# DLRM tower: gram operand packed to 27 slots, compares split in halves, and first-tile set-up reordered across PE, DVE and ACT

A Trainium2 kernel in raw Bass, reviewed for correctness before it was run.

## The reference

~~~python
import numpy as np
import jax
import jax.numpy as jnp
def _softmax(x, axis=-1):
    return jax.nn.softmax(x, axis=axis)
def _gelu(x):
    return jax.nn.gelu(x, approximate=True)
def _silu(x):
    return jax.nn.silu(x)
def _sigmoid(x):
    return jax.nn.sigmoid(x)
def _layernorm(x, axis=-1, eps=1e-05):
    m = jnp.mean(x, axis=axis, keepdims=True)
    v = jnp.var(x, axis=axis, keepdims=True)
    return (x - m) / jnp.sqrt(v + eps)
def _scatter_add(tgt, idx, src, axis=0):
    return tgt.at[idx].add(src)
def _segment_sum(src, seg, n):
    return jax.ops.segment_sum(src, seg, n)
kernel_name = 'mk_dlrm_tower_d1_rec_r8_52d903'
def setup_inputs(seed: int=0):
    np.random.seed(seed)
    _w = jnp.asarray
    def _rec_inputs():
        import jax
        import jax.numpy as jnp
        _tk = jax.random.key(seed)
        ids = jnp.stack([jax.random.randint(jax.random.fold_in(_tk, 200 + f), (512,), 0, v, jnp.int32) for f, v in enumerate([12500, 12500, 1250, 12500, 12500, 125000, 1000, 1000, 1000, 12500, 12500, 1250, 1000, 1000, 12500, 1250, 12500, 12500, 1250, 1000, 1000, 1000, 1000, 1000, 1000, 1000])], axis=1)
        tbl_0 = 0.05 * jax.random.normal(jax.random.fold_in(_tk, 500 + 0), (12500, 128), jnp.float32)
        tbl_1 = 0.05 * jax.random.normal(jax.random.fold_in(_tk, 500 + 1), (12500, 128), jnp.float32)
        tbl_2 = 0.05 * jax.random.normal(jax.random.fold_in(_tk, 500 + 2), (1250, 128), jnp.float32)
        tbl_3 = 0.05 * jax.random.normal(jax.random.fold_in(_tk, 500 + 3), (12500, 128), jnp.float32)
        tbl_4 = 0.05 * jax.random.normal(jax.random.fold_in(_tk, 500 + 4), (12500, 128), jnp.float32)
        tbl_5 = 0.05 * jax.random.normal(jax.random.fold_in(_tk, 500 + 5), (125000, 128), jnp.float32)
        tbl_6 = 0.05 * jax.random.normal(jax.random.fold_in(_tk, 500 + 6), (1000, 128), jnp.float32)
        tbl_7 = 0.05 * jax.random.normal(jax.random.fold_in(_tk, 500 + 7), (1000, 128), jnp.float32)
        tbl_8 = 0.05 * jax.random.normal(jax.random.fold_in(_tk, 500 + 8), (1000, 128), jnp.float32)
        tbl_9 = 0.05 * jax.random.normal(jax.random.fold_in(_tk, 500 + 9), (12500, 128), jnp.float32)
        tbl_10 = 0.05 * jax.random.normal(jax.random.fold_in(_tk, 500 + 10), (12500, 128), jnp.float32)
        tbl_11 = 0.05 * jax.random.normal(jax.random.fold_in(_tk, 500 + 11), (1250, 128), jnp.float32)
        tbl_12 = 0.05 * jax.random.normal(jax.random.fold_in(_tk, 500 + 12), (1000, 128), jnp.float32)
        tbl_13 = 0.05 * jax.random.normal(jax.random.fold_in(_tk, 500 + 13), (1000, 128), jnp.float32)
        tbl_14 = 0.05 * jax.random.normal(jax.random.fold_in(_tk, 500 + 14), (12500, 128), jnp.float32)
        tbl_15 = 0.05 * jax.random.normal(jax.random.fold_in(_tk, 500 + 15), (1250, 128), jnp.float32)
        tbl_16 = 0.05 * jax.random.normal(jax.random.fold_in(_tk, 500 + 16), (12500, 128), jnp.float32)
        tbl_17 = 0.05 * jax.random.normal(jax.random.fold_in(_tk, 500 + 17), (12500, 128), jnp.float32)
        tbl_18 = 0.05 * jax.random.normal(jax.random.fold_in(_tk, 500 + 18), (1250, 128), jnp.float32)
        tbl_19 = 0.05 * jax.random.normal(jax.random.fold_in(_tk, 500 + 19), (1000, 128), jnp.float32)
        tbl_20 = 0.05 * jax.random.normal(jax.random.fold_in(_tk, 500 + 20), (1000, 128), jnp.float32)
        tbl_21 = 0.05 * jax.random.normal(jax.random.fold_in(_tk, 500 + 21), (1000, 128), jnp.float32)
        tbl_22 = 0.05 * jax.random.normal(jax.random.fold_in(_tk, 500 + 22), (1000, 128), jnp.float32)
        tbl_23 = 0.05 * jax.random.normal(jax.random.fold_in(_tk, 500 + 23), (1000, 128), jnp.float32)
        tbl_24 = 0.05 * jax.random.normal(jax.random.fold_in(_tk, 500 + 24), (1000, 128), jnp.float32)
        tbl_25 = 0.05 * jax.random.normal(jax.random.fold_in(_tk, 500 + 25), (1000, 128), jnp.float32)
        _rk = jax.random.fold_in(_tk, 7)
        r_dense_features = -0.000292821 + 1.00034 * jax.random.normal(jax.random.fold_in(_rk, 101), (512, 128), jnp.float32)
        W_top1 = 0.0405887 * jax.random.normal(jax.random.fold_in(_tk, 801), (607, 512), jnp.float32)
        W_top2 = 0.0441942 * jax.random.normal(jax.random.fold_in(_tk, 802), (512, 256), jnp.float32)
        W_top3 = 0.0625 * jax.random.normal(jax.random.fold_in(_tk, 803), (256, 1), jnp.float32)
        b_top1 = jnp.zeros((512,), jnp.float32)
        b_top2 = jnp.zeros((256,), jnp.float32)
        return (r_dense_features, ids, tbl_0, tbl_1, tbl_2, tbl_3, tbl_4, tbl_5, tbl_6, tbl_7, tbl_8, tbl_9, tbl_10, tbl_11, tbl_12, tbl_13, tbl_14, tbl_15, tbl_16, tbl_17, tbl_18, tbl_19, tbl_20, tbl_21, tbl_22, tbl_23, tbl_24, tbl_25, W_top1, b_top1, W_top2, b_top2, W_top3)
    r_dense_features, ids, tbl_0, tbl_1, tbl_2, tbl_3, tbl_4, tbl_5, tbl_6, tbl_7, tbl_8, tbl_9, tbl_10, tbl_11, tbl_12, tbl_13, tbl_14, tbl_15, tbl_16, tbl_17, tbl_18, tbl_19, tbl_20, tbl_21, tbl_22, tbl_23, tbl_24, tbl_25, W_top1, b_top1, W_top2, b_top2, W_top3 = _rec_inputs()
    def _L0_rec_setup():
        import jax, jax.numpy as jnp
        import numpy as np
        F = 26
        _TRIU_I, _TRIU_J = np.triu_indices(F + 1, k=1)
        key = jax.random.key(seed)
        k1, k2 = jax.random.split(key)
        B, D = (4096, 128)
        dense_features = jax.random.normal(k1, (B, D), dtype=jnp.float32)
        sparse_features = jax.random.normal(k2, (B, F, D), dtype=jnp.float32)
        return {'dense_features': dense_features, 'sparse_features': sparse_features}
    _L0_rec_all = _L0_rec_setup()
    _L0_rec_in = {k: v for k, v in _L0_rec_all.items() if k in ()}
    del _L0_rec_all
    return {'r_dense_features': r_dense_features, 'ids': ids, 'tbl_0': tbl_0, 'tbl_1': tbl_1, 'tbl_2': tbl_2, 'tbl_3': tbl_3, 'tbl_4': tbl_4, 'tbl_5': tbl_5, 'tbl_6': tbl_6, 'tbl_7': tbl_7, 'tbl_8': tbl_8, 'tbl_9': tbl_9, 'tbl_10': tbl_10, 'tbl_11': tbl_11, 'tbl_12': tbl_12, 'tbl_13': tbl_13, 'tbl_14': tbl_14, 'tbl_15': tbl_15, 'tbl_16': tbl_16, 'tbl_17': tbl_17, 'tbl_18': tbl_18, 'tbl_19': tbl_19, 'tbl_20': tbl_20, 'tbl_21': tbl_21, 'tbl_22': tbl_22, 'tbl_23': tbl_23, 'tbl_24': tbl_24, 'tbl_25': tbl_25, 'W_top1': W_top1, 'b_top1': b_top1, 'W_top2': W_top2, 'b_top2': b_top2, 'W_top3': W_top3}
def reference(r_dense_features, ids, tbl_0, tbl_1, tbl_2, tbl_3, tbl_4, tbl_5, tbl_6, tbl_7, tbl_8, tbl_9, tbl_10, tbl_11, tbl_12, tbl_13, tbl_14, tbl_15, tbl_16, tbl_17, tbl_18, tbl_19, tbl_20, tbl_21, tbl_22, tbl_23, tbl_24, tbl_25, W_top1, b_top1, W_top2, b_top2, W_top3):
    import jax
    import jax.numpy as jnp
    def _L0_rec_ref(dense_features, sparse_features):
        import jax, jax.numpy as jnp
        import numpy as np
        F = 26
        _TRIU_I, _TRIU_J = np.triu_indices(F + 1, k=1)
        combined = jnp.concatenate([dense_features[:, None, :], sparse_features], axis=1)
        interactions = jnp.einsum('bfd,bgd->bfg', combined, combined)
        interactions_flat = interactions[:, _TRIU_I, _TRIU_J]
        return jnp.concatenate([dense_features, interactions_flat], axis=1)
    e = jnp.stack([tbl_0[ids[:, 0]], tbl_1[ids[:, 1]], tbl_2[ids[:, 2]], tbl_3[ids[:, 3]], tbl_4[ids[:, 4]], tbl_5[ids[:, 5]], tbl_6[ids[:, 6]], tbl_7[ids[:, 7]], tbl_8[ids[:, 8]], tbl_9[ids[:, 9]], tbl_10[ids[:, 10]], tbl_11[ids[:, 11]], tbl_12[ids[:, 12]], tbl_13[ids[:, 13]], tbl_14[ids[:, 14]], tbl_15[ids[:, 15]], tbl_16[ids[:, 16]], tbl_17[ids[:, 17]], tbl_18[ids[:, 18]], tbl_19[ids[:, 19]], tbl_20[ids[:, 20]], tbl_21[ids[:, 21]], tbl_22[ids[:, 22]], tbl_23[ids[:, 23]], tbl_24[ids[:, 24]], tbl_25[ids[:, 25]]], axis=1)
    z = _L0_rec_ref(r_dense_features, e)
    z = z.reshape(z.shape[0], -1)
    h = jnp.concatenate([z, r_dense_features], axis=1)
    h = jnp.maximum(h @ W_top1 + b_top1, 0.0)
    h = jnp.maximum(h @ W_top2 + b_top2, 0.0)
    y = h @ W_top3
    return y
_drawn_inputs = setup_inputs
def setup_inputs(seed=0):
    import zlib
    import numpy as np
    out = dict(_drawn_inputs(seed))
    spreads = {'b_top1': (0.0, 0.1), 'b_top2': (0.0, 0.1)}
    factors = {}
    for name, (base, spread) in spreads.items():
        noise = np.random.default_rng([zlib.crc32(name.encode()), seed]).standard_normal(out[name].shape)
        drawn = base * np.exp(spread * noise) if base else spread * noise
        out[name] = jnp.asarray(drawn.astype(out[name].dtype))
    for name, factor in factors.items():
        out[name] = (out[name] * factor).astype(out[name].dtype)
    return out
~~~

## The kernel before

This version passed the check below.

~~~python
import concourse.bass as bass
from concourse import mybir
from contextlib import ExitStack
P = 128
NF = 26
D = 128
BATCH = 512
TILES = BATCH // P
SLOTS = NF + 1
ROWS = 32
QUADS = 4
HALF = (SLOTS - 1) // 2
Z_CHUNKS = 3
Z_RUNS = SLOTS // Z_CHUNKS
Z_ROWS = Z_RUNS * HALF
WRAP = SLOTS + HALF
H1, H2 = 512, 256
M1, M2 = H1 // P, H2 // P
OH_TABLES = 7
G_TABLES = NF - OH_TABLES
DENSE_SLOT = G_TABLES
OH_SLOT = G_TABLES + 1
VOCAB = 1000
CH = 8
VP = VOCAB // CH
ACT_COMPARES = (1, 4, 6)
DVE_COMPARES = (0, 2, 3, 5)
OH_BUFFERS = 3
GROUPS = [(0, 4), (4, 8), (8, 12), (12, 15), (15, 18), (18, 20)]
NG = len(GROUPS)
assert GROUPS[-1][1] == OH_SLOT
def dlrm_tower(nc, dense, ids_p, ids_t, tables, w1_pairs, w1_dense, b1, w2, b2, w3, out):
    f32, bf16, i32, u32 = mybir.dt.float32, mybir.dt.bfloat16, mybir.dt.int32, mybir.dt.uint32
    ALU, ACT = mybir.AluOpType, mybir.ActivationFunctionType
    with ExitStack() as ctx:
        def sb(name, shape, dt=f32):
            return ctx.enter_context(nc.sbuf_tensor(name, shape, dt))
        def bank(name, cols=512):
            return ctx.enter_context(nc.psum_tensor(name, [P, cols], f32))
        def sem(name):
            return ctx.enter_context(nc.semaphore(name))
        def sems(name, n):
            return [sem(f"{name}{i}") for i in range(n)]
        ident = sb("ident", [P, P])
        row_id = sb("row_id", [P, CH])
        neg_row_id = sb("neg_row_id", [P, CH])
        ids_sb = sb("ids_sb", [P, TILES, NF], i32)
        ids_bc = sb("ids_bc", [P, OH_TABLES, BATCH], i32)
        tab = sb("tab", [P, OH_TABLES, CH, D])
        rest = sb("rest", [P, OH_TABLES, CH, D])
        part2 = sb("part2", [P, OH_TABLES, CH, D], bf16)
        onehot = sb("onehot", [P, OH_BUFFERS, CH, BATCH], bf16)
        distance = sb("distance", [P, CH, BATCH], bf16)
        pickedT = sb("pickedT", [P, OH_TABLES, BATCH])
        emb = sb("emb", [P, 2, OH_SLOT, D])
        XT = sb("XT", [P, P, ROWS])
        denseT = sb("denseT", [P, P])
        Zd = sb("Zd", [P, ROWS * (WRAP + 1)])
        pairs = sb("pairs", [P, SLOTS * HALF])
        zT = sb("zT", [P, Z_CHUNKS, P])
        w1_sb = sb("w1_sb", [P, Z_CHUNKS, H1])
        w1d_sb = sb("w1d_sb", [P, 2, H1])
        w1s_sb = sb("w1s_sb", [P, H1])
        w2_sb = sb("w2_sb", [P, M1, H2])
        w3_sb = sb("w3_sb", [P, M2])
        b1_sb = sb("b1_sb", [P, M1])
        b2_sb = sb("b2_sb", [P, M2])
        h1T = sb("h1T", [P, M1, P])
        h2T = sb("h2T", [P, M2, P])
        y_row = sb("y_row", [1, BATCH])
        tab_hi = tab[:, :, :, :].bitcast(bf16).rearrange("p k c (d two) -> p k c d two", two=2)[:, :, :, :, 1]
        rest_hi = rest[:, :, :, :].bitcast(bf16).rearrange("p k c (d two) -> p k c d two", two=2)[:, :, :, :, 1]
        parts = (tab_hi, rest_hi, part2)
        bank_xt = [bank("bank_xt0"), bank("bank_xt1")]
        bank_gram = bank("bank_gram", 1024)
        bank_z = bank("bank_z")
        bank_h1 = [bank("bank_h1a"), bank("bank_h1b")]
        bank_h2 = bank("bank_h2")
        ids_loaded = sem("ids_loaded")
        ids_bc_loaded = sems("ids_bc_loaded", OH_TABLES)
        tab_loaded = sems("tab_loaded", OH_TABLES)
        w1d_loaded = sem("w1d_loaded")
        weights_loaded = sem("weights_loaded")
        dense_loaded = sems("dense_loaded", TILES)
        gathered = [sems(f"gathered{a}_", NG) for a in range(2)]
        zeroed = sem("zeroed")
        consts_ready = sem("consts_ready")
        neg_ready = sem("neg_ready")
        pad_zeroed = sem("pad_zeroed")
        w1s_ready = sem("w1s_ready")
        ids_spread = sem("ids_spread")
        dve_onehot = sem("dve_onehot")
        act_distance = sem("act_distance")
        act_onehot = sem("act_onehot")
        rest_ready = sem("rest_ready")
        part2_ready = sem("part2_ready")
        picked = sem("picked")
        picked_out = sem("picked_out")
        picked_laid = sem("picked_laid")
        transposed = sem("transposed")
        xt_ready = [sem("xt_ready0"), sem("xt_ready1")]
        gram_ready = sem("gram_ready")
        gram_spread = sem("gram_spread")
        pairs_ready = sem("pairs_ready")
        z_ready = sem("z_ready")
        zT_ready = sem("zT_ready")
        h1_sum = sem("h1_sum")
        h1_act = sem("h1_act")
        h1_dve = sem("h1_dve")
        h2_sum = sem("h2_sum")
        h2_act = sem("h2_act")
        h2_dve = sem("h2_dve")
        y_sum = sem("y_sum")
        y_ready = sem("y_ready")
        stored = sem("stored")
        g_dmas = [min(hi, G_TABLES) - lo for lo, hi in GROUPS]
        def wait_onehot(eng, k):
            if k in DVE_COMPARES:
                eng.wait_ge(dve_onehot, DVE_COMPARES.index(k) + 1)
            else:
                eng.wait_ge(act_onehot, ACT_COMPARES.index(k) + 1)
        def wait_onehot_buffer(eng, k):
            if k >= OH_BUFFERS:
                eng.wait_ge(picked, k - OH_BUFFERS + 1)
        block = ctx.enter_context(nc.Block())
        @block.sync
        def _(sp):
            def load_dense(t):
                sp.dma_start(emb[:, t % 2, DENSE_SLOT, :], dense[t * P:(t + 1) * P, :]).then_inc(dense_loaded[t], 16)
            def load_ids_bc(k):
                f = G_TABLES + k
                sp.dma_start(ids_bc[0:VP, k, :], ids_t[f:f + 1, :].to_broadcast((VP, BATCH))).then_inc(ids_bc_loaded[k], 16)
            def load_table(k):
                sp.dma_start(tab[0:VP, k, :, :],
                             tables[G_TABLES + k].rearrange("(p c) d -> p c d", c=CH)).then_inc(tab_loaded[k], 16)
            sp.dma_start(ids_sb[:, :, :], ids_p).then_inc(ids_loaded, 16)
            load_ids_bc(0)
            load_table(0)
            load_ids_bc(1)
            load_table(1)
            load_dense(0)
            load_dense(1)
            for k in range(2, OH_TABLES):
                load_ids_bc(k)
                load_table(k)
            sp.dma_start(w1d_sb[:, :, :], w1_dense.rearrange("(a p) h -> p a h", p=P)).then_inc(w1d_loaded, 16)
            sp.dma_start(w1_sb[0:Z_ROWS, :, :], w1_pairs.rearrange("(q k) h -> k q h", k=Z_ROWS)).then_inc(weights_loaded, 16)
            sp.dma_start(w2_sb[:, :, :], w2.rearrange("(k p) h -> p k h", p=P)).then_inc(weights_loaded, 16)
            sp.dma_start(b1_sb[:, :], b1).then_inc(weights_loaded, 16)
            sp.dma_start(b2_sb[:, :], b2).then_inc(weights_loaded, 16)
            sp.dma_start(w3_sb[:, :], w3).then_inc(weights_loaded, 16)
            for t in range(2, TILES):
                sp.wait_ge(transposed, (t - 1) * NG)
                load_dense(t)
            sp.wait_ge(y_ready, TILES)
            sp.dma_start(out.rearrange("b o -> o b"), y_row[:, :]).then_inc(stored, 16)
            sp.wait_ge(stored, 16)
        @block.gpsimd
        def _(pool):
            pool.iota(row_id[:, :], pattern=[[1, CH]], base=0, channel_multiplier=CH,
                      allow_small_or_imprecise_dtypes=True).then_inc(consts_ready, 1)
            pool.memset(ident[:, :], 0.0).then_inc(zeroed, 1)
            pool.wait_ge(zeroed, 1)
            pool.affine_select(out=ident[:, :], in_=ident[:, :], compare_op=ALU.not_equal, fill=1.0,
                               base=0, pattern=[[-1, P]], channel_multiplier=1).then_inc(consts_ready, 1)
            pool.wait_ge(ids_loaded, 16)
            for t in range(TILES):
                for g, (lo, hi) in enumerate(GROUPS):
                    if t >= 2:
                        pool.wait_ge(transposed, (t - 2) * NG + g + 1)
                    for f in range(lo, min(hi, G_TABLES)):
                        pool.indirect_dma_start(
                            out=emb[:, t % 2, f, :], out_offset=None, in_=tables[f][:, :],
                            in_offset=bass.IndirectOffsetOnAxis(ap=ids_sb[:, t, f:f + 1].bitcast(u32), axis=0),
                        ).then_inc(gathered[t % 2][g], 16)
        @block.tensor
        def _(pe):
            def pick_rows(k):
                pe.wait_ge(tab_loaded[k], 16)
                wait_onehot(pe, k)
                if k >= 2:
                    pe.wait_ge(picked_out, k - 1)
                for n, part in enumerate(parts):
                    if n == 1:
                        pe.wait_ge(rest_ready, k + 1)
                    if n == 2:
                        pe.wait_ge(part2_ready, k + 1)
                    for c in range(CH):
                        last = nc.tensor.matmul(bank_h1[k % 2][:, :], part[0:VP, k, c, :],
                                                onehot[0:VP, k % OH_BUFFERS, c, :],
                                                start=(n == 0 and c == 0), stop=(n == 2 and c == CH - 1))
                last.then_inc(picked, 1)
            def transpose_group(t, g):
                lo, hi = GROUPS[g]
                n = t * NG + g
                pe.wait_ge(gathered[t % 2][g], (t // 2 + 1) * 16 * g_dmas[g])
                if g == NG - 1:
                    pe.wait_ge(dense_loaded[t], 16)
                if n >= 2:
                    pe.wait_ge(xt_ready[g % 2], n // 2)
                for slot in range(lo, hi):
                    last = nc.tensor.transpose(bank_xt[g % 2][:, (slot - lo) * P:(slot - lo + 1) * P],
                                               emb[:, t % 2, slot, :], ident[:, :])
                last.then_inc(transposed, 1)
            def tile(t):
                more = t + 1 < TILES
                pe.wait_ge(xt_ready[0], (t + 1) * (NG // 2))
                pe.wait_ge(xt_ready[1], (t + 1) * (NG // 2))
                pe.wait_ge(picked_laid, t + 1)
                if t:
                    pe.wait_ge(gram_spread, t)
                for i in range(P // QUADS):
                    for s in range(QUADS):
                        b = s * ROWS + i
                        last = nc.tensor.matmul(bank_gram[s * ROWS:(s + 1) * ROWS, i * ROWS:i * ROWS + SLOTS],
                                                XT[:, b, :], XT[:, b, 0:SLOTS], start=True, stop=True)
                last.then_inc(gram_ready, 1)
                pe.wait_ge(w1s_ready, 1)
                if t:
                    pe.wait_ge(h1_act, t)
                    pe.wait_ge(h1_dve, t)
                else:
                    pe.wait_ge(picked_out, OH_TABLES)
                sums = [bank_h1[m // 2][:, (m % 2) * P:(m % 2 + 1) * P] for m in range(M1)]
                for m in range(M1):
                    nc.tensor.matmul(sums[m], w1s_sb[:, m * P:(m + 1) * P], denseT[:, :],
                                     start=(m % 2 == 0), stop=False, skip_group_check=True)
                if more:
                    for g in range(3):
                        transpose_group(t + 1, g)
                pe.wait_ge(pairs_ready, t + 1)
                if t:
                    pe.wait_ge(h2_act, t)
                for q in range(Z_CHUNKS):
                    last = nc.tensor.transpose(bank_z[0:Z_ROWS, q * P:(q + 1) * P],
                                               pairs[:, q * Z_ROWS:(q + 1) * Z_ROWS], ident[:, :])
                last.then_inc(z_ready, 1)
                if more:
                    transpose_group(t + 1, 3)
                pe.wait_ge(zT_ready, t + 1)
                pe.wait_ge(weights_loaded, 16 * 5)
                for m in range(M1):
                    for q in range(Z_CHUNKS):
                        last = nc.tensor.matmul(sums[m], w1_sb[0:Z_ROWS, q, m * P:(m + 1) * P], zT[0:Z_ROWS, q, :],
                                                start=False, stop=(q == Z_CHUNKS - 1), skip_group_check=True)
                    if m % 2:
                        last.then_inc(h1_sum, 1)
                if more:
                    transpose_group(t + 1, 4)
                if t:
                    pe.wait_ge(h2_dve, t)
                    pe.wait_ge(y_ready, t)
                for half in range(2):
                    pe.wait_ge((h1_act, h1_dve)[half], t + 1)
                    for m in range(M2):
                        for k in range(2 * half, 2 * half + 2):
                            last = nc.tensor.matmul((bank_z, bank_h2)[m][:, 0:P], w2_sb[:, k, m * P:(m + 1) * P],
                                                    h1T[:, k, :], start=(k == 0), stop=(k == M1 - 1))
                        if half:
                            last.then_inc(h2_sum, 1)
                pe.wait_ge(h2_act, t + 1)
                pe.wait_ge(h2_dve, t + 1)
                for k in range(M2):
                    last = nc.tensor.matmul(bank_h2[0:1, 2 * P:3 * P], w3_sb[:, k:k + 1], h2T[:, k, :],
                                            start=(k == 0), stop=(k == M2 - 1))
                last.then_inc(y_sum, 1)
                if more:
                    transpose_group(t + 1, 5)
            pe.wait_ge(consts_ready, 2)
            after = {1: (0,), 2: (1, 2), 3: (3,), 4: (4, 5)}
            for k in range(OH_TABLES):
                pick_rows(k)
                for g in after.get(k, ()):
                    transpose_group(0, g)
            for t in range(TILES):
                tile(t)
        @block.vector
        def _(dve):
            def compare(k):
                n = DVE_COMPARES.index(k)
                dve.wait_ge(ids_spread, n + 1)
                wait_onehot_buffer(dve, k)
                ids = bank_gram[0:VP, (n % 2) * BATCH:(n % 2 + 1) * BATCH].rearrange("p (a b) -> p a b", a=1)
                nc.vector.tensor_tensor(
                    onehot[0:VP, k % OH_BUFFERS, :, :], ids.to_broadcast((VP, CH, BATCH)),
                    row_id[0:VP, :].rearrange("p (c a) -> p c a", a=1).to_broadcast((VP, CH, BATCH)),
                    ALU.is_equal).then_inc(dve_onehot, 1)
            def split(k):
                dve.wait_ge(tab_loaded[k], 16)
                nc.vector.tensor_tensor(rest[0:VP, k, :, :], tab[0:VP, k, :, :], tab_hi[0:VP, k, :, :],
                                        ALU.subtract).then_inc(rest_ready, 1)
                dve.wait_ge(rest_ready, k + 1)
                nc.vector.tensor_tensor(part2[0:VP, k, :, :], rest[0:VP, k, :, :], rest_hi[0:VP, k, :, :],
                                        ALU.subtract).then_inc(part2_ready, 1)
            def lay_group(t, g):
                lo, hi = GROUPS[g]
                dve.wait_ge(transposed, t * NG + g + 1)
                nc.vector.tensor_copy(XT[:, :, lo:hi].rearrange("p b s -> p s b"),
                                      bank_xt[0][:, 0:(hi - lo) * P].rearrange("p (s b) -> p s b", b=P)
                                      ).then_inc(xt_ready[0], 1)
            def tile(t):
                more = t + 1 < TILES
                dve.wait_ge(gram_ready, t + 1)
                gram = bank_gram[:, :].rearrange("p (i c) -> p c i", c=ROWS)
                zd = Zd[:, 0:ROWS * WRAP].rearrange("p (r c) -> p c r", c=WRAP)
                nc.vector.transpose(zd[:, 0:SLOTS, :], gram[:, 0:SLOTS, :])
                nc.vector.transpose(zd[:, SLOTS:WRAP, :], gram[:, 0:HALF, :]).then_inc(gram_spread, 1)
                dve.wait_ge(gram_spread, t + 1)
                if t:
                    dve.wait_ge(z_ready, t)
                nc.vector.tensor_copy(pairs[:, :].rearrange("p (j s) -> p j s", s=HALF),
                                      Zd[:, :].rearrange("p (r c) -> p r c", c=WRAP + 1)[:, 0:SLOTS, 1:1 + HALF]
                                      ).then_inc(pairs_ready, 1)
                if more:
                    lay_group(t + 1, 0)
                    lay_group(t + 1, 2)
                dve.wait_ge(h1_sum, t * 2 + 2)
                for m in range(M1 // 2, M1):
                    last = nc.vector.tensor_scalar(h1T[:, m, :], bank_h1[1][:, (m % 2) * P:(m % 2 + 1) * P],
                                                   b1_sb[:, m:m + 1], 0.0, ALU.add, ALU.max)
                last.then_inc(h1_dve, 1)
                if more:
                    lay_group(t + 1, 4)
                dve.wait_ge(h2_sum, t * 2 + 2)
                nc.vector.tensor_scalar(h2T[:, 1, :], bank_h2[:, 0:P], b2_sb[:, 1:2], 0.0,
                                        ALU.add, ALU.max).then_inc(h2_dve, 1)
            dve.wait_ge(consts_ready, 1)
            nc.vector.tensor_scalar(neg_row_id[:, :], row_id[:, :], -1.0, None, ALU.mult).then_inc(neg_ready, 1)
            nc.vector.memset(XT[:, :, SLOTS:ROWS], 0.0).then_inc(pad_zeroed, 1)
            compare(0)
            split(0)
            split(1)
            compare(2)
            lay_group(0, 0)
            split(2)
            compare(3)
            lay_group(0, 2)
            split(3)
            split(4)
            compare(5)
            lay_group(0, 4)
            split(5)
            split(6)
            dve.wait_ge(w1d_loaded, 16)
            nc.vector.tensor_tensor(w1s_sb[:, :], w1d_sb[:, 0, :], w1d_sb[:, 1, :], ALU.add).then_inc(w1s_ready, 1)
            dve.wait_ge(weights_loaded, 16 * 5)
            for t in range(TILES):
                tile(t)
        @block.scalar
        def _(act):
            def spread_ids(k):
                n = DVE_COMPARES.index(k)
                act.wait_ge(ids_bc_loaded[k], 16)
                if n >= 2:
                    act.wait_ge(dve_onehot, n - 1)
                nc.scalar.copy(bank_gram[0:VP, (n % 2) * BATCH:(n % 2 + 1) * BATCH],
                               ids_bc[0:VP, k, :]).then_inc(ids_spread, 1)
            def measure(k):
                n = ACT_COMPARES.index(k)
                act.wait_ge(ids_bc_loaded[k], 16)
                act.wait_ge(neg_ready, 1)
                if n:
                    act.wait_ge(act_onehot, n)
                for c in range(CH):
                    nc.scalar.activation(distance[0:VP, c, :], ids_bc[0:VP, k, :], ACT.Square,
                                         bias=neg_row_id[0:VP, c:c + 1]).then_inc(act_distance, 1)
            def compare(k):
                n = ACT_COMPARES.index(k)
                act.wait_ge(act_distance, (n + 1) * CH)
                wait_onehot_buffer(act, k)
                nc.scalar.activation(onehot[0:VP, k % OH_BUFFERS, :, :], distance[0:VP, :, :], ACT.Relu,
                                     bias=1.0, scale=-1.0).then_inc(act_onehot, 1)
            def take_picked(k):
                act.wait_ge(picked, k + 1)
                nc.scalar.copy(pickedT[:, k, :], bank_h1[k % 2][:, :]).then_inc(picked_out, 1)
            def lay_picked(t):
                if t == 0:
                    act.wait_ge(pad_zeroed, 1)
                else:
                    act.wait_ge(gram_ready, t)
                act.wait_ge(picked_out, OH_TABLES)
                nc.scalar.copy(XT[:, :, OH_SLOT:SLOTS].rearrange("p b s -> p s b"),
                               pickedT[:, :, t * P:(t + 1) * P]).then_inc(picked_laid, 1)
            def lay_group(t, g):
                lo, hi = GROUPS[g]
                act.wait_ge(transposed, t * NG + g + 1)
                if g == NG - 1:
                    nc.scalar.copy(denseT[:, :], bank_xt[1][:, (DENSE_SLOT - lo) * P:(DENSE_SLOT - lo + 1) * P])
                nc.scalar.copy(XT[:, :, lo:hi].rearrange("p b s -> p s b"),
                               bank_xt[1][:, 0:(hi - lo) * P].rearrange("p (s b) -> p s b", b=P)
                               ).then_inc(xt_ready[1], 1)
            def tile(t):
                more = t + 1 < TILES
                if more:
                    lay_picked(t + 1)
                    lay_group(t + 1, 1)
                act.wait_ge(z_ready, t + 1)
                nc.scalar.copy(zT[0:Z_ROWS, :, :].rearrange("p q b -> p (q b)"),
                               bank_z[0:Z_ROWS, 0:Z_CHUNKS * P]).then_inc(zT_ready, 1)
                if more:
                    lay_group(t + 1, 3)
                act.wait_ge(h1_sum, t * 2 + 1)
                for m in range(M1 // 2):
                    last = nc.scalar.activation(h1T[:, m, :], bank_h1[0][:, m * P:(m + 1) * P], ACT.Relu,
                                                bias=b1_sb[:, m:m + 1])
                last.then_inc(h1_act, 1)
                act.wait_ge(h2_sum, t * 2 + 1)
                nc.scalar.activation(h2T[:, 0, :], bank_z[:, 0:P], ACT.Relu, bias=b2_sb[:, 0:1]).then_inc(h2_act, 1)
                act.wait_ge(y_sum, t + 1)
                nc.scalar.copy(y_row[:, t * P:(t + 1) * P], bank_h2[0:1, 2 * P:3 * P]).then_inc(y_ready, 1)
                if more:
                    lay_group(t + 1, 5)
            spread_ids(0)
            measure(1)
            spread_ids(2)
            compare(1)
            spread_ids(3)
            take_picked(0)
            measure(4)
            take_picked(1)
            compare(4)
            lay_group(0, 1)
            spread_ids(5)
            take_picked(2)
            lay_group(0, 3)
            measure(6)
            take_picked(3)
            compare(6)
            take_picked(4)
            lay_group(0, 5)
            take_picked(5)
            take_picked(6)
            lay_picked(0)
            act.wait_ge(weights_loaded, 16 * 5)
            for t in range(TILES):
                tile(t)
def pair_rows():
    feature = list(range(1, 1 + G_TABLES)) + [0] + list(range(1 + G_TABLES, SLOTS))
    order = []
    for j in range(SLOTS):
        for step in range(1, HALF + 1):
            a, b = sorted((feature[j], feature[(j + step) % SLOTS]))
            order.append(D + a * (2 * SLOTS - a - 1) // 2 + (b - a - 1))
    return order
def kernel(**inputs):
    import numpy as np
    import concourse.bacc as bacc
    from concourse import mybir as mb
    from concourse.bass_utils import run_bass_kernel_spmd
    ids = np.asarray(inputs["ids"])
    w1 = np.asarray(inputs["W_top1"])
    n_pairs = SLOTS * HALF
    laid = {
        "dense": np.asarray(inputs["r_dense_features"]),
        "ids_p": ids.reshape(TILES, P, NF).transpose(1, 0, 2),
        "ids_t": ids.transpose(),
        "w1_pairs": w1[np.array(pair_rows())],
        "w1_dense": np.concatenate([w1[0:D], w1[D + n_pairs:]]),
        "b1": np.asarray(inputs["b_top1"]).reshape(M1, P).transpose(),
        "w2": np.asarray(inputs["W_top2"]),
        "b2": np.asarray(inputs["b_top2"]).reshape(M2, P).transpose(),
        "w3": np.asarray(inputs["W_top3"]).reshape(M2, P).transpose(),
    }
    for f in range(NF):
        laid[f"tbl_{f}"] = np.asarray(inputs[f"tbl_{f}"])
    nc = bacc.Bacc("TRN2", target_bir_lowering=False, num_devices=1)
    arrays, args = {}, {}
    for name, a in laid.items():
        a = np.ascontiguousarray(a)
        arrays[f"in_{name}"] = a
        args[name] = nc.dram_tensor(f"in_{name}", a.shape, mb.dt.from_np(a.dtype), kind="ExternalInput").ap()
    out = nc.dram_tensor("out_y", (BATCH, 1), mb.dt.float32, kind="ExternalOutput").ap()
    tables = [args.pop(f"tbl_{f}") for f in range(NF)]
    dlrm_tower(nc, tables=tables, out=out, **args)
    result = run_bass_kernel_spmd(nc, [arrays], core_ids=[0])
    return result.results[0]["out_y"]
~~~

## The change

The change shortens the prologue before the first batch tile. It drops the five padding slots from `XT`, so the gram matmuls load 27 columns instead of 32, and one memset clears the PSUM rows they no longer write. Each Vector one-hot compare becomes two half instructions, so the PE can start a table after the first half. Transposes are issued one table earlier (group 4 two), and the first tile's picked rows are laid out in two steps, the last table straight from PSUM.

~~~diff
--- before.py
+++ after.py
@@ -52,9 +52,9 @@
         onehot = sb("onehot", [P, OH_BUFFERS, CH, BATCH], bf16)
         distance = sb("distance", [P, CH, BATCH], bf16)
         pickedT = sb("pickedT", [P, OH_TABLES, BATCH])
         emb = sb("emb", [P, 2, OH_SLOT, D])
-        XT = sb("XT", [P, P, ROWS])
+        XT = sb("XT", [P, P, SLOTS])
         denseT = sb("denseT", [P, P])
         Zd = sb("Zd", [P, ROWS * (WRAP + 1)])
         pairs = sb("pairs", [P, SLOTS * HALF])
         zT = sb("zT", [P, Z_CHUNKS, P])
@@ -86,8 +86,9 @@
         zeroed = sem("zeroed")
         consts_ready = sem("consts_ready")
         neg_ready = sem("neg_ready")
         pad_zeroed = sem("pad_zeroed")
+        picked_laid_0 = sem("picked_laid_0")
         w1s_ready = sem("w1s_ready")
         ids_spread = sem("ids_spread")
         dve_onehot = sem("dve_onehot")
         act_distance = sem("act_distance")
@@ -113,11 +114,11 @@
         y_sum = sem("y_sum")
         y_ready = sem("y_ready")
         stored = sem("stored")
         g_dmas = [min(hi, G_TABLES) - lo for lo, hi in GROUPS]
-        def wait_onehot(eng, k):
+        def wait_onehot(eng, k, half):
             if k in DVE_COMPARES:
-                eng.wait_ge(dve_onehot, DVE_COMPARES.index(k) + 1)
+                eng.wait_ge(dve_onehot, 2 * DVE_COMPARES.index(k) + half + 1)
             else:
                 eng.wait_ge(act_onehot, ACT_COMPARES.index(k) + 1)
         def wait_onehot_buffer(eng, k):
             if k >= OH_BUFFERS:
@@ -176,17 +177,18 @@
         @block.tensor
         def _(pe):
             def pick_rows(k):
                 pe.wait_ge(tab_loaded[k], 16)
-                wait_onehot(pe, k)
                 if k >= 2:
                     pe.wait_ge(picked_out, k - 1)
                 for n, part in enumerate(parts):
                     if n == 1:
                         pe.wait_ge(rest_ready, k + 1)
                     if n == 2:
                         pe.wait_ge(part2_ready, k + 1)
                     for c in range(CH):
+                        if n == 0 and c % (CH // 2) == 0:
+                            wait_onehot(pe, k, c // (CH // 2))
                         last = nc.tensor.matmul(bank_h1[k % 2][:, :], part[0:VP, k, c, :],
                                                 onehot[0:VP, k % OH_BUFFERS, c, :],
                                                 start=(n == 0 and c == 0), stop=(n == 2 and c == CH - 1))
                 last.then_inc(picked, 1)
@@ -208,13 +210,16 @@
                 pe.wait_ge(xt_ready[1], (t + 1) * (NG // 2))
                 pe.wait_ge(picked_laid, t + 1)
                 if t:
                     pe.wait_ge(gram_spread, t)
+                else:
+                    pe.wait_ge(pad_zeroed, 1)
+                    pe.wait_ge(picked_laid_0, 1)
                 for i in range(P // QUADS):
                     for s in range(QUADS):
                         b = s * ROWS + i
-                        last = nc.tensor.matmul(bank_gram[s * ROWS:(s + 1) * ROWS, i * ROWS:i * ROWS + SLOTS],
-                                                XT[:, b, :], XT[:, b, 0:SLOTS], start=True, stop=True)
+                        last = nc.tensor.matmul(bank_gram[s * ROWS:s * ROWS + SLOTS, i * ROWS:i * ROWS + SLOTS],
+                                                XT[:, b, :], XT[:, b, :], start=True, stop=True)
                 last.then_inc(gram_ready, 1)
                 pe.wait_ge(w1s_ready, 1)
                 if t:
                     pe.wait_ge(h1_act, t)
@@ -266,9 +271,9 @@
                 last.then_inc(y_sum, 1)
                 if more:
                     transpose_group(t + 1, 5)
             pe.wait_ge(consts_ready, 2)
-            after = {1: (0,), 2: (1, 2), 3: (3,), 4: (4, 5)}
+            after = {0: (0,), 1: (1, 2), 2: (3, 4), 3: (5,)}
             for k in range(OH_TABLES):
                 pick_rows(k)
                 for g in after.get(k, ()):
                     transpose_group(0, g)
@@ -280,12 +285,13 @@
                 n = DVE_COMPARES.index(k)
                 dve.wait_ge(ids_spread, n + 1)
                 wait_onehot_buffer(dve, k)
                 ids = bank_gram[0:VP, (n % 2) * BATCH:(n % 2 + 1) * BATCH].rearrange("p (a b) -> p a b", a=1)
-                nc.vector.tensor_tensor(
-                    onehot[0:VP, k % OH_BUFFERS, :, :], ids.to_broadcast((VP, CH, BATCH)),
-                    row_id[0:VP, :].rearrange("p (c a) -> p c a", a=1).to_broadcast((VP, CH, BATCH)),
-                    ALU.is_equal).then_inc(dve_onehot, 1)
+                for c in (0, CH // 2):
+                    rows = row_id[0:VP, c:c + CH // 2].rearrange("p (c a) -> p c a", a=1)
+                    nc.vector.tensor_tensor(
+                        onehot[0:VP, k % OH_BUFFERS, c:c + CH // 2, :], ids.to_broadcast((VP, CH // 2, BATCH)),
+                        rows.to_broadcast((VP, CH // 2, BATCH)), ALU.is_equal).then_inc(dve_onehot, 1)
             def split(k):
                 dve.wait_ge(tab_loaded[k], 16)
                 nc.vector.tensor_tensor(rest[0:VP, k, :, :], tab[0:VP, k, :, :], tab_hi[0:VP, k, :, :],
                                         ALU.subtract).then_inc(rest_ready, 1)
@@ -325,9 +331,8 @@
                 nc.vector.tensor_scalar(h2T[:, 1, :], bank_h2[:, 0:P], b2_sb[:, 1:2], 0.0,
                                         ALU.add, ALU.max).then_inc(h2_dve, 1)
             dve.wait_ge(consts_ready, 1)
             nc.vector.tensor_scalar(neg_row_id[:, :], row_id[:, :], -1.0, None, ALU.mult).then_inc(neg_ready, 1)
-            nc.vector.memset(XT[:, :, SLOTS:ROWS], 0.0).then_inc(pad_zeroed, 1)
             compare(0)
             split(0)
             split(1)
             compare(2)
@@ -336,10 +341,11 @@
             compare(3)
             lay_group(0, 2)
             split(3)
             split(4)
+            lay_group(0, 4)
             compare(5)
-            lay_group(0, 4)
+            nc.vector.memset(bank_gram[:, :], 0.0).then_inc(pad_zeroed, 1)
             split(5)
             split(6)
             dve.wait_ge(w1d_loaded, 16)
             nc.vector.tensor_tensor(w1s_sb[:, :], w1d_sb[:, 0, :], w1d_sb[:, 1, :], ALU.add).then_inc(w1s_ready, 1)
@@ -351,9 +357,9 @@
             def spread_ids(k):
                 n = DVE_COMPARES.index(k)
                 act.wait_ge(ids_bc_loaded[k], 16)
                 if n >= 2:
-                    act.wait_ge(dve_onehot, n - 1)
+                    act.wait_ge(dve_onehot, 2 * (n - 1))
                 nc.scalar.copy(bank_gram[0:VP, (n % 2) * BATCH:(n % 2 + 1) * BATCH],
                                ids_bc[0:VP, k, :]).then_inc(ids_spread, 1)
             def measure(k):
                 n = ACT_COMPARES.index(k)
@@ -372,16 +378,16 @@
                                      bias=1.0, scale=-1.0).then_inc(act_onehot, 1)
             def take_picked(k):
                 act.wait_ge(picked, k + 1)
                 nc.scalar.copy(pickedT[:, k, :], bank_h1[k % 2][:, :]).then_inc(picked_out, 1)
-            def lay_picked(t):
-                if t == 0:
-                    act.wait_ge(pad_zeroed, 1)
-                else:
+            def lay_picked(t, tables, src, done):
+                if t:
                     act.wait_ge(gram_ready, t)
+                nc.scalar.copy(XT[:, :, OH_SLOT + tables[0]:OH_SLOT + tables[1]].rearrange("p b s -> p s b"),
+                               src).then_inc(done, 1)
+            def lay_picked_tile(t):
                 act.wait_ge(picked_out, OH_TABLES)
-                nc.scalar.copy(XT[:, :, OH_SLOT:SLOTS].rearrange("p b s -> p s b"),
-                               pickedT[:, :, t * P:(t + 1) * P]).then_inc(picked_laid, 1)
+                lay_picked(t, (0, OH_TABLES), pickedT[:, :, t * P:(t + 1) * P], picked_laid)
             def lay_group(t, g):
                 lo, hi = GROUPS[g]
                 act.wait_ge(transposed, t * NG + g + 1)
                 if g == NG - 1:
@@ -391,9 +397,9 @@
                                ).then_inc(xt_ready[1], 1)
             def tile(t):
                 more = t + 1 < TILES
                 if more:
-                    lay_picked(t + 1)
+                    lay_picked_tile(t + 1)
                     lay_group(t + 1, 1)
                 act.wait_ge(z_ready, t + 1)
                 nc.scalar.copy(zT[0:Z_ROWS, :, :].rearrange("p q b -> p (q b)"),
                                bank_z[0:Z_ROWS, 0:Z_CHUNKS * P]).then_inc(zT_ready, 1)
@@ -421,17 +427,21 @@
             compare(4)
             lay_group(0, 1)
             spread_ids(5)
             take_picked(2)
+            measure(6)
             lay_group(0, 3)
-            measure(6)
             take_picked(3)
             compare(6)
+            lay_group(0, 5)
             take_picked(4)
-            lay_group(0, 5)
             take_picked(5)
-            take_picked(6)
-            lay_picked(0)
+            last = OH_TABLES - 1
+            act.wait_ge(picked_out, last)
+            lay_picked(0, (0, last), pickedT[:, 0:last, 0:P], picked_laid_0)
+            act.wait_ge(picked, OH_TABLES)
+            lay_picked(0, (last, last + 1), bank_h1[last % 2][:, 0:P].rearrange("p (s b) -> p s b", s=1), picked_laid)
+            take_picked(last)
             act.wait_ge(weights_loaded, 16 * 5)
             for t in range(TILES):
                 tile(t)
 def pair_rows():
~~~

## The check

The check is the build for the chip, then a run in the instruction-level simulator with its race detector on. The run must end, and the outputs must be finite and agree with the reference within bounds. The ways it can end:

A. it passes
B. a data race: two accesses to the same memory (SBUF, PSUM or DRAM) that nothing orders, a PSUM bank conflict among them
C. a semaphore race: a wait that different increments can meet, or an increment or clear that is not ordered with a wait and can change what the wait sees
D. deadlock or hang: instructions wait on each other for ever, whether the build finds the cycle, the simulator stops, or the run times out
E. NaN or inf turns up in an output or on the way
F. wrong values: finite, but they differ from the reference by more than the check allows
G. a read of memory that was never written or still holds another tile's data, or an access out of bounds
H. the build refuses the kernel: no space, an operand or instruction that the hardware rules do not allow, or a check of the builder such as low-precision accumulation
I. the chip stops the program with an error

## The review, before the run

**PSUM rows 27..31 of each quadrant.** The gram output is now `bank_gram[s * ROWS:s * ROWS + SLOTS, ...]`, but the DVE transpose still reads all 128 partitions. `nc.vector.memset(bank_gram[:, :], 0.0)` writes the missing rows. `start=True` clears bits and not data, so the zeros survive all four tiles. After the transpose those rows become r = 27..31 of `Zd`. `pairs` reads position j*41+1..13 with j ≤ 26, which ends at 1079 = 26*40+39, so it never uses them. They only have to be written and finite.

**Order around the memset.** ACT's last write to the bank is `spread_ids(5)`, and `compare(5)` waits for `ids_spread` 4 first. The PE's first gram matmul waits for `pad_zeroed`. The transpose's read of the zeros follows through `gram_ready`.

The remaining hazard is on DVE itself. `compare(5)` reads columns 512..1023 and the memset overwrites them next, with no wait on `dve_onehot` 8. This is a write after a read on one in-order engine, and the Trainium skill's VectorE page reports stale data only for same-engine read after write. The kernel does guard a similar ACT case, `act.wait_ge(act_onehot, n)` before `distance` is rewritten. This spot deserves the least trust.

**`dve_onehot` counts.** There are two increments per DVE compare, eight in all. The PE waits for 2*index+half+1, giving 1,2 / 3,4 / 5,6 / 7,8. `spread_ids` waits for `2 * (n - 1)`: 2 for n=2 and 4 for n=3, exactly both halves of the previous reader of that bank. ACT-compared tables wait for the same full value at both halves. Both halves sit behind `wait_onehot_buffer`, so buffer reuse is covered.

**Deadlock, prologue.**
- PE order is pick 0, g0, pick 1, g1 g2, pick 2, g3 g4, pick 3, g5, picks 4 to 6.
- g2 needs DVE `lay_group(0, 0)`, which follows `compare(2)` and needs only `ids_spread` 2 and transposed 1.
- g3 needs ACT `lay_group(0, 1)`, behind picked 2.
- g4 needs DVE `lay_group(0, 2)`, behind `compare(3)` (picked 1, `ids_spread` 3).
- g5 needs ACT `lay_group(0, 3)`, behind picked 3 and `dve_onehot` 4.
- Pick 5 needs `compare(5)`, behind transposed 5 and picked 3.
- Pick 6 needs `picked_out` 5 and `act_onehot` 3, behind transposed 6 and picked 4.
- Every wait is met by earlier work, so there is no cycle.

**`bank_h1` and picked rows.** `lay_picked(0, (last, last + 1), ...)` reads `bank_h1[0]` after picked 7, and table 6 does use bank 0. The PE rewrites that bank only after `picked_out` 7, which `take_picked(last)` raises after this read. The six-table copy waits for `picked_out` 6, covering its own-engine read after write. `picked_laid` gets one increment per tile, matching t+1; `picked_laid_0` has one increment and one wait.

**`XT`.** All 27 slots are written: 0..19 by the six groups, 20..25 and 26 by the two picked copies. Writers are disjoint in bytes. Later tiles still wait for `gram_ready` before overwriting. Removing the old `pad_zeroed` wait from `lay_picked` is safe because no pad remains.

**Shapes and legality.** M=27 starts at partitions 0, 32, 64 and 96 and stays within one quadrant. Odd M already occurs (117 and 1). The 27-element pitch is 108 bytes, aligned for fp32. The s=1 rearrange gives [128,1,128] on both sides. The memset is fp32 over two banks, and the bank total is still 8. SBUF use shrinks.

**Numerics.** The one-hot values and the three-part table sum are unchanged. Table 6's first tile is the same fp32 copy without the `pickedT` detour.

Chances: A 66%, B 19%, C 1%, D 2%, E 2%, F 2%, G 2%, H 5%, I 1%.

Forecast: A.

## The result

The version failed with a data race.

~~~text
RaceCondition: Single-core race (core 0)
WRITE(bank_gram) without proper synchronization with prior op READ(bank_gram) which is DVE instruction #22, but this WRITE is only synchronized with DVE instructions through #18.
Prior Instruction I-1408 : DVE TensorTensor out=[dt.bfloat16@onehot_set+10240:[[12288, 125], [1, 2048]]] in=[dt.float32@bank_gram_set+512:[[1024, 125], [0, 4], [1, 512]], dt.float32@row_id_set+4:[[8, 125], [1, 4], [0, 512]]] op=AluOpType.is_equal  update:S[dve_onehot]++1
Current Instruction I-1409 : DVE Memset out=[dt.float32@bank_gram_set:[[1024, 128], [1, 1024]]] mode=Const constant=0  update:S[pad_zeroed]++1
~~~

## The repair

A later version passed the same check. Against the failing version:

~~~diff
--- before.py
+++ after.py
@@ -212,7 +212,6 @@
                 if t:
                     pe.wait_ge(gram_spread, t)
                 else:
-                    pe.wait_ge(pad_zeroed, 1)
                     pe.wait_ge(picked_laid_0, 1)
                 for i in range(P // QUADS):
                     for s in range(QUADS):
@@ -332,6 +331,7 @@
                                         ALU.add, ALU.max).then_inc(h2_dve, 1)
             dve.wait_ge(consts_ready, 1)
             nc.vector.tensor_scalar(neg_row_id[:, :], row_id[:, :], -1.0, None, ALU.mult).then_inc(neg_ready, 1)
+            nc.vector.memset(bank_gram[:, :], 0.0).then_inc(pad_zeroed, 1)
             compare(0)
             split(0)
             split(1)
@@ -344,7 +344,6 @@
             split(4)
             lay_group(0, 4)
             compare(5)
-            nc.vector.memset(bank_gram[:, :], 0.0).then_inc(pad_zeroed, 1)
             split(5)
             split(6)
             dve.wait_ge(w1d_loaded, 16)
@@ -416,6 +415,7 @@
                 nc.scalar.copy(y_row[:, t * P:(t + 1) * P], bank_h2[0:1, 2 * P:3 * P]).then_inc(y_ready, 1)
                 if more:
                     lay_group(t + 1, 5)
+            act.wait_ge(pad_zeroed, 1)
             spread_ids(0)
             measure(1)
             spread_ids(2)
~~~

## Which parts matter

Each of these was run through the same check:

- the repair without its part at lines 215 to 215 (from `pe.wait_ge(pad_zeroed, 1)`) of the failing version: passed the check
- only the part of the repair at lines 335 to 335 (from `compare(0)`) of the failing version: failed with a data race ("PsumBankConflict: PSUM bank conflict (core 0): Activation WRITE(bank_gram) and the earlier DVE WRITE(bank_gram) both use PSUM bank 2, partitions 0-31, and nothing orders them: the earlier instruction is DVE instruction #2 and engine Activation is only synchronized with DVE instructions through #0. Two engines may not access one 2048-byte PSUM bank within the same 32-partition quadrant at the same time, reads included and whether or not their bytes overlap (here partitions 0-127 on DVE and 0-124 on Activation): the bank is one single-ported RAM per partit")
- only the part of the repair at lines 347 to 347 (from `nc.vector.memset(bank_gram[:, :], 0.0).then_inc(pad_zeroed, 1)`) of the failing version: deadlocked ("DeadlockException: Deadlock detected! / simulate(): machine quiescent with 26 timeline(s) still parked — deadlock: /   core 0 I-1421: parked on SemWait { wait: SyncWait { sync_type: semaphore, id: 151, ant_name: Some("gram_ready"), wait_mode: sem_ge_imm, wait_value: Some(1), wait_reg: None }, receive_overhead_ns: 7 }")
- only the part of the repair at lines 419 to 419 (from `spread_ids(0)`) of the failing version: deadlocked ("DeadlockException: Deadlock detected! / simulate(): machine quiescent with 51 timeline(s) still parked — deadlock: /   core 0 I-1370: parked on SemWait { wait: SyncWait { sync_type: semaphore, id: 139, ant_name: Some("ids_spread"), wait_mode: sem_ge_imm, wait_value: Some(1), wait_reg: None }, receive_overhead_ns: 7 }")
- the repair without its part at lines 335 to 335 (from `compare(0)`) of the failing version: deadlocked ("DeadlockException: Deadlock detected! / simulate(): machine quiescent with 51 timeline(s) still parked — deadlock: /   core 0 I-1369: parked on SemWait { wait: SyncWait { sync_type: semaphore, id: 139, ant_name: Some("ids_spread"), wait_mode: sem_ge_imm, wait_value: Some(1), wait_reg: None }, receive_overhead_ns: 7 }")
- the repair without its part at lines 419 to 419 (from `spread_ids(0)`) of the failing version: failed with a data race ("PsumBankConflict: PSUM bank conflict (core 0): Activation WRITE(bank_gram) and the earlier DVE WRITE(bank_gram) both use PSUM bank 2, partitions 0-31, and nothing orders them: the earlier instruction is DVE instruction #2 and engine Activation is only synchronized with DVE instructions through #0. Two engines may not access one 2048-byte PSUM bank within the same 32-partition quadrant at the same time, reads included and whether or not their bytes overlap (here partitions 0-127 on DVE and 0-124 on Activation): the bank is one single-ported RAM per partit")

## Why

**The fault.** The change put `nc.vector.memset(bank_gram[:, :], 0.0).then_inc(pad_zeroed, 1)` on DVE directly after `compare(5)`, with no wait between them. `compare(5)` reads `bank_gram`, and the memset overwrites the same bytes. No semaphore wait holds the memset until those reads are complete.

**Counting to the message.** DVE instructions in code order are:

- `neg_row_id` 1
- `compare(0)` 2–3, `split(0)` 4–5, `split(1)` 6–7
- `compare(2)` 8–9, `lay_group(0, 0)` 10, `split(2)` 11–12
- `compare(3)` 13–14, `lay_group(0, 2)` 15, `split(3)` 16–17
- `split(4)` 18–19, `lay_group(0, 4)` 20
- `compare(5)` 21–22, memset 23

So #22 is the second half of `compare(5)`. The operands agree. `onehot_set+10240` is buffer 5 % 3 = 2 at 8192, plus c = 4 at 4 × 512 = 2048. `bank_gram_set+512` is n = 3 with n % 2 = 1. `row_id_set+4` is c = 4.

"Through #18" also follows. The last wait by which DVE learns anything newer of its own progress is `dve.wait_ge(rest_ready, k + 1)` inside `split(4)`, and that covers #18. The later waits, on `transposed`, `ids_spread` and `picked`, prove nothing newer about DVE. The reads of `compare(3)`, #13–14 in the other bank, are covered. Those of `compare(5)` are not. #21 reads the same columns and is equally uncovered, though the message names only #22.

**What the repair does.** The memset moves ahead of `compare(0)`, where it is DVE instruction 2 and the first access to `bank_gram`. There is then no earlier read to overwrite. ACT gets `act.wait_ge(pad_zeroed, 1)` before `spread_ids(0)`, the first write by another engine. `compare(0)` waits for `ids_spread`, so DVE's reads are ordered too. This removes the hazard; it does not merely silence the checker.

**The runs of parts.** Three edits work together.

- Early memset without the ACT wait: a bank conflict between the memset and `spread_ids(0)` on PSUM bank 2. Both runs with line 335 but without line 419 show it, with the late memset kept or deleted.
- ACT wait alone: a deadlock. ACT stands at `pad_zeroed` ahead of `spread_ids(0)`. DVE stands at `ids_spread` 1 in `compare(0)`, with the memset still after `compare(5)`. ACT waits for the memset, and DVE waits for ACT's copy.
- Late memset deleted alone: a deadlock, because nothing raises `pad_zeroed`. PE stops at its wait for it before the first gram matmuls, so `gram_ready` never rises.
- Repair without the early memset: the same lack of any increment, now stopping ACT before `spread_ids(0)`.

Deleting `pe.wait_ge(pad_zeroed, 1)` has nothing to do with the fault: the repair that keeps this line passed. The wait is redundant after the repair, because ACT waits for `pad_zeroed` before everything it does and PE waits for ACT's `picked_laid_0`.

**What the zeros are for.** After the move, `spread_ids` overwrites partitions 0–124 of both banks with ids. Only partitions 125–127 keep their zeros. The unwritten gram rows therefore need to be written and finite, not zero, because `pairs` never takes them.

**Not settled.** The early memset with the late one also kept and the ACT wait added was not run. A smaller repair, `dve.wait_ge(dve_onehot, 2 * len(DVE_COMPARES))` (8) before the late memset, would by the count extend the coverage to #22; not run.

## On a chip

Harm on a chip is not shown. The Trainium skill's VectorE page measures stale data for a same-engine read after write and gives no measurement for a write after a read. By the code, the memset writes columns 0–511 before it reaches the columns that `compare(5)` reads, so the checker may be the only objector here; that is an inference from the column order.

## The review in hindsight

The review found the exact pair of instructions, named it as the spot deserving the least trust, and gave B 19%, but forecast A.

The step that went wrong is "This is a write after a read on one in-order engine, and the Trainium skill's VectorE page reports stale data only for same-engine read after write." It took a statement about what was measured on silicon as a rule for the race detector. That the detector would accept program order for a write after a read was assumed without support.

The code pointed the other way. The passing version holds ACT at `act.wait_ge(act_onehot, n)` before `distance` is rewritten, which is this same case on another in-order engine. The review quoted that line and still discounted it.

Counting DVE's own waits would have sharpened the suspicion. The one that covers the newest DVE work before the memset is `rest_ready` 5 in `split(4)`, at instruction 18, and the reads in question are 21 and 22.

The checks of `dve_onehot` counts, deadlock, `bank_h1` reuse and `XT` were not contradicted by any run.

## What to carry to other kernels

When an instruction that overwrites a buffer is added or moved, list the earlier reads and writes on its own engine, if that is DVE, ACT or Pool, as well as on others, and find the semaphore wait or explicit drain that covers the last of them on each engine. Here the race detector did not take program order on DVE as ordering a write after a read. When initialisation moves to the front instead, the first access by another engine must be ordered after it: without the ACT wait, the runs above ended in a PSUM bank conflict.
